# A change to a kernel

A Trainium2 kernel in Tile for eight cores. Each change is traced through the code before it is run; then its result is given, and at the end why.

## The inputs

From the reference program:

~~~python
kernel_name = 'mk_seq_postln_d1_jaxref_r4_db6922'
~~~

The reference program's inputs, by name, type and shape, before any split over the cores:

~~~text
L0_attn_x: bfloat16 [4, 1024, 256]
L0_attn_W_DQ: bfloat16 [256, 64]
L0_attn_W_UQ: bfloat16 [64, 256]
L0_attn_W_QR: bfloat16 [64, 128]
L0_attn_W_DKV: bfloat16 [256, 64]
L0_attn_W_UK: bfloat16 [64, 256]
L0_attn_W_UV: bfloat16 [64, 256]
L0_attn_W_KR: bfloat16 [256, 8]
L0_attn_W_O: bfloat16 [256, 256]
L0_ffn_Wg: bfloat16 [256, 8]
L0_ffn_W1: bfloat16 [8, 256, 512]
L0_ffn_b1: bfloat16 [8, 512]
L0_ffn_W2: bfloat16 [8, 512, 256]
L0_ffn_b2: bfloat16 [8, 256]
~~~

## The kernel

This version passes the check below.

~~~python
import math
import ml_dtypes
import numpy as np
from concourse import bass, mybir
BF = mybir.dt.bfloat16
F32 = mybir.dt.float32
ACTF = mybir.ActivationFunctionType
ALU = mybir.AluOpType
S, D, H, E, F = 1024, 256, 16, 8, 512
NQ = S // 2
EPS = 1e-5
CSC = 1.0 / math.sqrt(24.0)
def input_shard_spec():
    return {"L0_attn_x": (("core_a", "core_b"), None, None)}
def _tables():
    bf = ml_dtypes.bfloat16
    inv = np.repeat(10000.0 ** (-np.arange(0, 8, 2) / 8.0), 2)
    place, krp = np.zeros((128, 4, 128)), np.zeros((128, 128))
    for d in range(8):
        for h in range(H):
            place[h * 8 + d, h // 4, 32 * (h % 4) + 16 + d] = 1.0
        for j in range(4):
            krp[d, 32 * j + 16 + d] = krp[8 + d, 32 * j + 16 + d] = 1.0
    cst = np.concatenate([np.eye(128), place.reshape(128, -1), krp], 1)
    p = np.arange(128)[:, None]
    i = np.arange(64)[None, :]
    tabs = []
    for par in range(2):
        m = np.where(p < 64, i >= p, (i >= p - 64) if par else (i > p - 64)).astype(float)
        cols = [m]
        for c in range(4):
            il = np.arange(64)
            tok = []
            for r in range(2):
                kb = 2 * c + r
                tok += [2 * (64 * kb + il) + par, 2 * (64 * kb + il) + 1 - par]
            ang = np.concatenate(tok)[None] * inv[:, None]
            kt = np.zeros((128, 256))
            kt[0:8], kt[8:16] = np.cos(ang), np.sin(ang)
            aq = (2 * (128 * c + np.arange(128)) + par)[None] * np.tile(inv, 16)[:, None]
            cols += [kt, np.cos(aq), np.sin(aq)]
        tabs.append(np.concatenate(cols, 1))
    return cst.astype(bf), np.stack(tabs).astype(bf)
LAT = {"PE": 200.0, "ACT": 170.0, "DVE": 155.0, "POOL": 160.0, "SP": 1900.0, "IN": 0.0}
class Buf:
    def __init__(self, cls, shape, dtype, name):
        self.cls, self.shape, self.dtype, self.name = (cls,) if isinstance(cls, str) else cls, shape, dtype, name
        self.ops, self.slot, self.tile, self.left = [], None, None, 0
    def __getitem__(self, k):
        return self.tile[k]
class Plan:
    def __init__(self, slots, pools, start):
        self.start, self.slots, self.pools = start, slots, pools
        self.ops, self.lw, self.rd = [], {}, {}
    def buf(self, cls, shape, dtype, name):
        return Buf(cls, shape, dtype, name)
    def op(self, key, alts, r=(), w=(), at=0.0, until=math.inf):
        o = dict(key=key, alts=alts, at=at, until=until, deps=set(), bufs=[], done=None, i=len(self.ops))
        for x in r:
            o["deps"] |= {(p, 1) for p in self.lw.get(x, ())}
        for x in w:
            o["deps"] |= {(p, 1) for p in self.lw.get(x, ())} | {(p, 0) for p in self.rd.get(x, ())}
        for x in w:
            self.lw[x], self.rd[x] = [o["i"]], []
        for x in r:
            self.rd.setdefault(x, []).append(o["i"])
        for x in list(r) + list(w):
            if isinstance(x, Buf) and x not in o["bufs"]:
                o["bufs"].append(x)
                x.left += 1
        self.ops.append(o)
        return o["i"]
    def run(self):
        engs = ("PE", "ACT", "DVE", "POOL", "SP", "IN")
        free = {e: self.start.get(e, 0.0) for e in engs}
        slot_at = {c: [0.0] * n for c, n in self.slots.items()}
        todo = sorted(self.ops, key=lambda o: (o["key"], o["i"]))
        ops, order, t = self.ops, [], 0.0
        def ready(o, eng):
            v = o["at"]
            for p, raw in o["deps"]:
                q = ops[p]
                if q["done"] is None:
                    return None
                v = max(v, q["done"] + (LAT[q["eng"]] if q["eng"] != eng else (130.0 if raw and eng in ("DVE", "ACT", "POOL") else 0.0)))
            for b in o["bufs"]:
                if b.slot is None:
                    v = max(v, min(min(slot_at[c]) for c in b.cls))
            return v
        while todo:
            nxt, placed = math.inf, False
            for o in [o for o in todo if o["until"] <= t]:
                todo.remove(o)
                for b in o["bufs"]:
                    b.left -= 1
                    if b.left == 0 and b.slot is not None:
                        slot_at[b.slot[0]][b.slot[1]] = t
            for o in todo:
                if any(ops[p]["done"] is None for p, _ in o["deps"]):
                    continue
                best = None
                for eng, ns, fn in o["alts"]:
                    v = max(ready(o, eng), free[eng])
                    if v <= t:
                        best = (eng, ns, fn)
                        break
                    nxt = min(nxt, v)
                if best is None:
                    continue
                eng, ns, fn = best
                for b in o["bufs"]:
                    if b.slot is None:
                        b.slot = min(((c, s) for c in b.cls for s in range(len(slot_at[c]))), key=lambda cs: slot_at[cs[0]][cs[1]])
                        slot_at[b.slot[0]][b.slot[1]] = math.inf
                o["eng"], o["start"], o["done"], o["fn"] = eng, t, t + ns, fn
                free[eng] = t + ns
                for b in o["bufs"]:
                    b.left -= 1
                    if b.left == 0:
                        slot_at[b.slot[0]][b.slot[1]] = t + ns + LAT[eng]
                order.append(o)
                todo.remove(o)
                placed = True
                break
            if not placed:
                if nxt is math.inf:
                    raise RuntimeError("no schedule: %s" % todo[0]["key"])
                t = nxt
        self.end = max(o["done"] for o in order)
        for o in order:
            for b in o["bufs"]:
                if b.tile is None:
                    b.tile = self.pools[b.slot[0]].tile(b.shape, b.dtype, tag="%s%d" % b.slot, bufs=1, name=b.name)
            o["fn"]()
def mm(n):
    return max(26.0, n * 0.513 + 2.5)
def act(n):
    return 50 + 0.833 * n
def dv(n, rate=1):
    return (62 + n / rate) / 0.96
def kernel(tc, ins, outs):
    nc = tc.nc
    out = outs[0]
    cst_np, tab_np = _tables()
    cst_d = nc.inline_tensor(cst_np, name="kcst")
    tab_d = nc.inline_tensor(tab_np, name="ktab")
    pid = nc.sync.partition_id()
    par = pid % 2
    x = ins["L0_attn_x"]
    ET = mybir.EngineType
    V_, A_, G_, T_ = nc.vector, nc.scalar, nc.gpsimd, nc.tensor
    with (
        tc.sbuf_pool(name="w", bufs=1) as wp,
        tc.sbuf_pool(name="work", bufs=2) as kp,
        tc.psum_pool(name="ps", bufs=1) as ps_,
        tc.manual_schedule(engines={ET.PE, ET.Activation, ET.DVE, ET.Pool, ET.SP}),
    ):
        def W(shape, name, dt=BF):
            return wp.tile(shape, dt, name=name)
        xo, xh = W([128, 4, D], "xo"), W([128, 4, D], "xh")
        xv = x[0, :, :].rearrange("(t p two) d -> two p t d", two=2, p=128)
        tab = W([128, tab_np.shape[2]], "tab")
        mask = tab[:, 0:64]
        def ld_x(a, b):
            nc.sync.dma_start(out=xo[:, a:b], in_=xv[bass.ds(par, 1), :, a:b, :])
            nc.sync.dma_start(out=xh[:, a:b], in_=xv[bass.ds(1 - par, 1), :, a:b, :])
        ld_x(0, 1)
        nc.sync.dma_start(out=tab[:, 0:576], in_=tab_d[bass.ds(par, 1), :, 0:576])
        cst = W([128, cst_np.shape[1]], "cst")
        ident = cst[:, 0:128]
        placeq = [cst[:, 128 + 128 * g : 256 + 128 * g] for g in range(4)]
        placek = cst[:, 640:768]
        wdq = W([128, 2, 128], "wdq")
        wkv = W([128, 2, 128], "wkv")
        wuv = W([128, 256], "wuv")
        wq = W([128, H, 32], "wq")
        wqr = W([128, 2, 128], "wqr")
        wk = W([128, H, 32], "wk")
        nc.scalar.dma_start(out=cst[:, 0:128], in_=cst_d[:, 0:128])
        zt = W([128, 512], "zt")
        V_.memset(zt[:], 0.0)
        V_.memset(wdq[:, :, 64:128], 0.0)
        V_.memset(wkv[:, :, 0:64], 0.0)
        V_.memset(wqr[64:128], 0.0)
        V_.memset(wq[:], 0.0)
        V_.memset(wk[:], 0.0)
        nc.scalar.dma_start(out=wdq[:, :, 0:64], in_=ins["L0_attn_W_DQ"][:, :].rearrange("(k p) n -> p k n", p=128))
        nc.scalar.dma_start(out=wkv[:, :, 64:128], in_=ins["L0_attn_W_DKV"][:, :].rearrange("(k p) n -> p k n", p=128))
        nc.gpsimd.dma_start(out=wkv[:, :, 0:8], in_=ins["L0_attn_W_KR"][:, :].rearrange("(k p) n -> p k n", p=128))
        nc.gpsimd.dma_start(out=wqr[0:64, 0, :], in_=ins["L0_attn_W_QR"][:, :])
        nc.gpsimd.dma_start(out=wq[0:64, :, 0:16], in_=ins["L0_attn_W_UQ"][:, :].rearrange("c (h d) -> c h d", d=16))
        nc.gpsimd.dma_start(out=wk[64:128, :, 0:16], in_=ins["L0_attn_W_UK"][:, :].rearrange("c (h d) -> c h d", d=16))
        nc.scalar.dma_start(out=cst[:, 128:], in_=cst_d[:, 128:])
        nc.scalar.dma_start(out=wuv[64:128, :], in_=ins["L0_attn_W_UV"][:, :])
        QT = [W([128, 4, 128], "QT%d" % t) for t in range(4)]
        KT = [W([128, 4, 256], "KT%d" % c) for c in range(4)]
        V = [W([128, 2, H, 17], "V%d" % c) for c in range(4)]
        G_.memset(wuv[0:64, :], 0.0)
        fixed = {"PZ": [W([128, 2, 512], "PZ%d" % i) for i in range(6)], "csK": [W([128, 256], "csK%d" % i) for i in range(2)]}
        for i in range(2):
            V_.memset(fixed["csK"][i][0:64], 0.0)
        for c in range(4):
            G_.memset(V[c][:, :, :, 16:17], 1.0)
        for i in range(6):
            G_.memset(fixed["PZ"][i][:, :, 0:64], 0.0)
        wo = W([128, 2, D], "wo")
        wg = W([128, 2, E], "wg")
        b1r = W([32, 128], "b1r")
        b2s = W([128, D], "b2s")
        w1 = [W([128, 2, 2, F], "w1_%d" % i) for i in range(4)]
        w2 = [W([128, 2, 4, D], "w2_%d" % i) for i in range(4)]
        ld_x(1, 2)
        nc.sync.dma_start(out=tab[:, 576:], in_=tab_d[bass.ds(par, 1), :, 576:])
        ld_x(2, 4)
        nc.sync.dma_start(out=wo[:], in_=ins["L0_attn_W_O"][:, :].rearrange("(k p) n -> p k n", p=128))
        nc.sync.dma_start(out=wg[:], in_=ins["L0_ffn_Wg"][:, :].rearrange("(k p) n -> p k n", p=128))
        nc.sync.dma_start(out=b1r[:], in_=ins["L0_ffn_b1"][:, :].rearrange("e (t p) -> (e t) p", p=128))
        G_.memset(b2s[:], 0.0)
        nc.sync.dma_start(out=b2s[0:8, :], in_=ins["L0_ffn_b2"][:, :])
        for i in range(4):
            e = 2 * i
            nc.sync.dma_start(out=w1[i][:], in_=ins["L0_ffn_W1"][e : e + 2, :, :].rearrange("e (k p) f -> p e k f", p=128))
            nc.sync.dma_start(out=w2[i][:], in_=ins["L0_ffn_W2"][e : e + 2, :, :].rearrange("e (k p) f -> p e k f", p=128))
        iota8 = W([128, 8], "iota8", F32)
        for e in range(E):
            G_.memset(iota8[:, e : e + 1], float(e))
        nhalf = W([128, 1], "nhalf", F32)
        G_.memset(nhalf[:], -0.5)
        pbp = [W([128, 128], "pbp%d" % t) for t in range(4)]
        for t in range(4):
            G_.memset(pbp[t][:], 0.0)
        slots = {"xsc": 2, "xP": 2, "xPT": 2, "PZ": 6, "csK": 2, "S": 1, "O": 1, "Y": 1, "M": 2}
        for nm, n in (("P", 8), ("xT", 2), ("csQ", 2), ("r1", 2), ("rk", 2), ("rq", 2), ("hs", 6)):
            slots[nm] = n
        for nm, n in (("at", 2), ("aT", 2), ("sml", 8), ("pT", 2)):
            slots[nm] = n
        class Fixed:
            def tile(self, shape, dtype, tag, bufs, name):
                return fixed[tag[:-1]][int(tag[-1])]
        pools = {c: (ps_ if c in ("S", "O", "Y", "M") else Fixed() if c in fixed else kp) for c in slots}
        slots["ix"] = 2
        pools["ix"] = kp
        cur = [Plan(slots, pools, {"POOL": 6500.0, "DVE": 2200.0, "ACT": 3600.0})]
        def op(*a, **k):
            return cur[0].op(*a, **k)
        def buf(*a):
            return cur[0].buf(*a)
        def pe(key, ns, fn, r=(), w=(), at=0.0):
            return op(key, [("PE", ns, fn)], r, w, at)
        def dve(key, ns, fn, r=(), w=(), at=0.0):
            return op(key, [("DVE", ns, fn)], r, w, at)
        def land(name, ns):
            op(-1, [("IN", 0.0, lambda: None)], (), [name], at=ns)
        for nm, ns in (("id", 3600), ("wdq", 4300), ("x0", 4800), ("wkv", 4700), ("wqr", 4600), ("tab0", 5600), ("wq", 5400), ("wk", 6200)):
            land(nm, ns)
        for nm, ns in (("place", 6000), ("wuv", 6000), ("x1", 7200), ("tab1", 8500), ("x2", 9500), ("x3", 9500), ("wo", 10500), ("wg", 10500)):
            land(nm, ns)
        for nm, ns in (("b1r", 11000), ("b2", 11500)):
            land(nm, ns)
        for i in range(4):
            land("w1_%d" % i, 14000 + 3200 * i)
            land("w2_%d" % i, 15600 + 3200 * i)
        wu = buf("Y", [128, 512], F32, "wu")
        for i in range(9):
            pe(-1000, 427, lambda: T_.matmul(wu[:], zt[:, 0:128], zt[:], start=True, stop=True), [], [wu], at=700)
        for i in range(120):
            op(
                1e9,
                [("PE", mm(256), lambda: T_.matmul(wu[:, 0:256], zt[:, 0:128], zt[:, 0:256], start=True, stop=True))],
                [],
                [wu],
                until=17000.0,
            )
        def rot_q():
            V_.tensor_scalar_mul(wqr[0:64, 1, 0::2], wqr[0:64, 0, 1::2], -1.0)
            V_.tensor_copy(wqr[0:64, 1, 1::2], wqr[0:64, 0, 0::2])
        def rot_k():
            V_.tensor_scalar_mul(wkv[:, :, 8:16:2], wkv[:, :, 1:8:2], -1.0)
            V_.tensor_copy(wkv[:, :, 9:16:2], wkv[:, :, 0:8:2])
        def place_k():
            V_.tensor_copy(
                wk[0:16].rearrange("c (g j) d -> c g (j d)", g=4), placek[0:16].unsqueeze(1).to_broadcast([16, 4, 128])
            )
        dve(-1, 160, rot_k, ["wkv"], ["wkv"])
        dve(-1, 160, rot_q, ["wqr"], ["wqr"])
        dve(-1, 200, place_k, ["wk", "place"], ["wk"])
        base = [0, 4, 8, 16, 24]
        def copy_op(key, n, o, i, r, w, first="DVE"):
            alts = [("DVE", dv(n), lambda: V_.tensor_copy(o(), i())), ("ACT", act(n), lambda: A_.copy(o(), i()))]
            op(key, alts if first == "DVE" else alts[::-1], r, w)
        def chunk(c):
            key = 10 * (base[c] - 7) if c else -100
            tb = tab[:, 64 + 512 * c : 64 + 512 * c + 512]
            tk = "tab0" if c == 0 else "tab1"
            xT = [buf("xT", [128, 2, 2, 64], BF, "xT%d" % k) for k in range(2)]
            for k in range(2):
                tp = buf("M", [128, 2, 128], BF, "tp")
                def tr(k=k, tp=tp):
                    for hf, src in ((0, xo), (1, xh)):
                        T_.transpose(tp[:, hf, :], src[:, c, k * 128 : (k + 1) * 128], ident)
                pe(key, 2 * mm(128), tr, ["x%d" % c, "id"], [tp])
                copy_op(
                    key,
                    256,
                    lambda k=k: xT[k][:].rearrange("p r h i -> p h r i"),
                    lambda tp=tp: tp[:].rearrange("p h (r i) -> p h r i", i=64),
                    [tp],
                    [xT[k]],
                )
            def xf(k):
                return xT[k][:].rearrange("p r h i -> p (r h i)")
            cp = buf("M", [128, 256], F32, "cp")
            def f_c():
                for k in range(2):
                    T_.matmul(cp[:], wkv[:, k, :], xf(k), start=k == 0, stop=k == 1)
            pe(key, 2 * mm(256), f_c, [xT[0], xT[1], "wkv"], [cp])
            qc = buf("M", [128, 128], F32, "qc")
            def f_qc():
                for k in range(2):
                    T_.matmul(qc[:].rearrange("p (r i) -> p r i", i=64), wdq[:, k, :], xT[k][:, :, 0, :], start=k == 0, stop=k == 1)
            pe(key, 2 * mm(128), f_qc, [xT[0], xT[1], "wdq"], [qc])
            csK = buf("csK", [128, 256], BF, "csK")
            dve(key, dv(256), lambda: V_.tensor_mul(csK[0:16], cp[0:16], tb[0:16, 0:256]), [cp, tk], [csK])
            copy_op(key, 256, lambda: csK[64:128], lambda: cp[64:128], [cp], ["csk%d" % c, csK], "ACT")
            csQ = buf("csQ", [128, 128], BF, "csQ")
            copy_op(key, 128, lambda: csQ[:], lambda: qc[:], [qc], [csQ])
            qp = buf("M", [128, 2, 128], F32, "qp")
            def f_qr():
                for i in range(2):
                    T_.matmul(qp[:, i], wqr[:, i, :], csQ[:], start=True, stop=True)
            pe(key, 2 * mm(128), f_qr, [csQ, "wqr"], [qp])
            r1 = buf("r1", [128, 2, 128], BF, "r1")
            rq = buf("rq", [128, 128], BF, "rq")
            dve(key, dv(256), lambda: V_.tensor_mul(r1[:], qp[:], tb[:, 256:512].rearrange("p (a b) -> p a b", a=2)), [qp, tk], [r1])
            dve(key, dv(128, 2), lambda: V_.tensor_add(rq[:], r1[:, 0], r1[:, 1]), [r1], [rq])
            for gp in range(2):
                kq = key + gp
                qg = buf("M", [128, 2, 128], F32, "qg")
                def f_q(gp=gp, qg=qg):
                    for i in range(2):
                        g = 2 * gp + i
                        T_.matmul(qg[:, i], wq[:, 4 * g : 4 * g + 4, :].rearrange("c h d -> c (h d)"), csQ[:], start=True, stop=False)
                        T_.matmul(qg[:, i], placeq[g], rq[:], start=False, stop=True)
                pe(kq, 4 * mm(128), f_q, [csQ, rq, "wq", "place"], [qg])
                copy_op(kq, 256, lambda gp=gp: QT[c][:, 2 * gp : 2 * gp + 2, :], lambda qg=qg: qg[:], [qg], ["QT%d.%d" % (c, gp)], "ACT")
                kp_ = buf("M", [128, 2, 256], F32, "kps")
                def f_k(gp=gp, kp_=kp_):
                    for i in range(2):
                        g = 2 * gp + i
                        T_.matmul(kp_[:, i], wk[:, 4 * g : 4 * g + 4, :].rearrange("c h d -> c (h d)"), csK[:], start=True, stop=True)
                pe(kq, 2 * mm(256), f_k, [csK, "wk"], [kp_])
                copy_op(kq, 512, lambda gp=gp: KT[c][:, 2 * gp : 2 * gp + 2, :], lambda kp_=kp_: kp_[:], [kp_], ["KT%d.%d" % (c, gp)])
            vps = buf("M", [128, 2, 256], F32, "vps")
            def f_v():
                for r in range(2):
                    T_.matmul(vps[:, r], csK[:, 128 * r : 128 * r + 128], wuv[:], start=True, stop=True)
            pe(key + 2, 2 * mm(256), f_v, [csK, "wuv"], [vps])
            copy_op(
                key + 2,
                512,
                lambda: V[c][:, :, :, 0:16],
                lambda: vps[:].rearrange("p r (h d) -> p r h d", d=16),
                [vps],
                ["V%d" % c],
            )
        b1t = W([128, 32], "b1t", F32)
        b1p = buf("M", [128, 32], BF, "b1p")
        pe(60, 130, lambda: T_.transpose(b1p[:], b1r[:], cst[0:32, 0:32]), ["b1r", "id"], [b1p])
        dve(60, dv(32), lambda: V_.tensor_copy(b1t[:], b1p[:]), [b1p], ["b1t"])
        ost = {}
        def attention(t):
            n_all = 16 * (2 * t + 2)
            cnt = [0]
            o = buf("O", [128, H, 17], F32, "o_ps")
            ost[t] = o
            full = list(range(2 * t))
            groups = [full[:2]] + ([full[2:]] if t > 1 else [])
            steps = [(g, first, kbs) for first, kbs in enumerate(groups) for g in range(4)]
            for si, (g, later, kbs) in enumerate(steps):
                key = 10 * (base[t] + si)
                if later:
                    segs = [(kb, 128 * i, 128 * i, 0) for i, kb in enumerate(kbs)]
                    lo, hi = 0, 128 * len(kbs)
                else:
                    segs = [(2 * t + 1, 0, 64, 64), (2 * t, 128, 128, 0)] + [(kb, 256 + 128 * i, 256 + 128 * i, 0) for i, kb in enumerate(kbs)]
                    lo, hi = 64, 256 + 128 * len(kbs)
                s = buf("S", [128, 4, 512], F32, "s_ps")
                def qk(s=s, segs=segs, g=g):
                    for kb, p0, c0, q0 in segs:
                        kc = 128 * (kb % 2)
                        for j in range(4):
                            r = slice(32 * j, 32 * j + 32)
                            T_.matmul(
                                s[:, j, c0 : c0 + 128 - q0], KT[kb // 2][r, g, kc : kc + 128], QT[t][r, g, q0:128], start=True, stop=True
                            )
                pe(
                    key,
                    220 + (hi - lo) * 0.513,
                    qk,
                    ["KT%d.%d" % (ck, g // 2) for ck in sorted({kb // 2 for kb, _, _, _ in segs})] + ["QT%d.%d" % (t, g // 2)],
                    [s],
                )
                for hf in range(2):
                    P = buf("P" if later else "PZ", [128, 2, 512], BF, "P")
                    op(
                        key,
                        [
                            (
                                "ACT",
                                act(2 * (hi - lo)),
                                lambda s=s, P=P, hf=hf, lo=lo, hi=hi: A_.activation(
                                    P[:, :, lo:hi], s[:, 2 * hf : 2 * hf + 2, lo:hi], ACTF.Exp, scale=CSC
                                ),
                            )
                        ],
                        [s],
                        [P],
                    )
                    if not later:
                        def mk(eng, P=P):
                            seg = P[:, :, 64:192].rearrange("p j (a b) -> p j a b", b=64)
                            eng.tensor_mul(seg, seg, mask.unsqueeze(1).unsqueeze(1).to_broadcast([128, 2, 2, 64]))
                        al = [("DVE", dv(256, 2), lambda f=mk: f(V_))]
                        if t:
                            al = [("POOL", 640, lambda f=mk: f(G_))] + al
                        op(key, al, [P, "tab0"], [P])
                    def pv(P=P, segs=segs, g=g, hf=hf):
                        for kb, p0, c0, q0 in segs:
                            for i in range(2):
                                h = 4 * g + 2 * hf + i
                                T_.matmul(
                                    o[:, h, :],
                                    P[:, i, p0 : p0 + 128],
                                    V[kb // 2][:, kb % 2, h, :],
                                    start=cnt[0] == 0,
                                    stop=cnt[0] == n_all - 1,
                                    skip_group_check=True,
                                )
                                cnt[0] += 1
                    pe(key, 27.0 * 2 * len(segs), pv, [P] + ["V%d" % ck for ck in sorted({kb // 2 for kb, _, _, _ in segs})], [o])
        def ln(key, dst, src, r, w, g):
            sm = buf("sml", [128, 16], F32, "lnsm")
            dve(key, dv(256), lambda: V_.bn_stats(sm[:, 0:6], src()), r, [sm])
            dve(key, 75, lambda: V_.bn_aggr(sm[:, 6:8], sm[:, 0:6]), [sm], [sm])
            dve(key, 70, lambda: V_.tensor_scalar_add(sm[:, 8:9], sm[:, 7:8], EPS), [sm], [sm])
            op(key, [("POOL", 460, lambda: G_.tensor_tensor(sm[:, 9:10], sm[:, 8:9], nhalf[:], ALU.pow))], [sm], [sm])
            dve(key, dv(256), lambda: V_.tensor_scalar(dst(), src(), sm[:, 6:7], sm[:, 9:10], ALU.subtract, ALU.mult), [sm] + r, w)
        x1 = [W([128, D], "x1_%d" % t) for t in range(4)]
        x1T = [W([128, 2, n], "x1T%d" % i) for i, n in enumerate((256, 128, 128))]
        pb = [W([128, 8], "pb%d" % t, F32) for t in range(4)]
        acc = [W([128, D], "acc%d" % t, F32) for t in range(4)]
        xT_of = {0: (0, 0), 1: (0, 128), 2: (1, 0), 3: (2, 0)}
        okb = W([128, 4, H], "okb")
        ones = W([128, 128], "ones")
        G_.memset(ones[:], 1.0)
        lim = W([128, 4], "lim", F32)
        G_.iota(lim[:], pattern=[[256, 4]], base=2, channel_multiplier=2, allow_small_or_imprecise_dtypes=True)
        dve(50, 100, lambda: V_.reciprocal(lim[:], lim[:]), [], ["lim"], 16000)
        dve(50, 200, lambda: V_.tensor_scalar_mul(lim[:], lim[:], 5000.0), ["lim"], ["lim"])
        def post(t, routed=True, check=True):
            key = 10 * base[t + 1] - 5
            o = ost[t]
            sm = buf("sml", [128, 72], F32, "sm")
            rd = sm
            at = buf("at", [128, H, 16], BF, "at")
            dve(key, 165, lambda: V_.reciprocal(sm[:, 0:16].unsqueeze(2), o[:, :, 16:17]), [o], [sm])
            dve(
                key,
                dv(256),
                lambda: V_.tensor_mul(at[:], o[:, :, 0:16], sm[:, 0:16].unsqueeze(2).to_broadcast([128, H, 16])),
                [o, sm],
                [at],
            )
            if check:
                dve(key + 1, 80, lambda: V_.tensor_scalar(sm[:, 16:32], sm[:, 0:16], 1e-7, None, ALU.is_ge), [sm], [sm])
                dve(
                    key + 1,
                    80,
                    lambda: V_.scalar_tensor_tensor(okb[:, t, :], sm[:, 0:16], lim[:, t : t + 1], sm[:, 16:32], ALU.is_le, ALU.mult),
                    [sm, "lim"],
                    ["ok%d" % t],
                )
            ap = buf("M", [128, 2, 128], BF, "aT_ps")
            def f_t():
                atf = at[:].rearrange("p h d -> p (h d)")
                for k in range(2):
                    T_.transpose(ap[:, k, :], atf[:, 128 * k : 128 * k + 128], ident)
            pe(key, 2 * mm(128), f_t, [at], [ap])
            aT = buf("aT", [128, 2, 128], BF, "aT")
            copy_op(key, 256, lambda: aT[:], lambda: ap[:], [ap], [aT])
            wps = buf("M", [128, 256], F32, "w_ps")
            def f_wo():
                T_.matmul(wps[:], ident, xo[:, t, :], start=True, stop=False)
                for k in range(2):
                    T_.matmul(wps[:], aT[:, k, :], wo[:, k, :], start=False, stop=k == 1)
            pe(key, 3 * mm(256), f_wo, [aT, "wo"], [wps])
            ln(key, lambda: x1[t][:], lambda: wps[:], [wps], ["x1_%d" % t], None)
            xt = buf("M", [128, 2, 128], BF, "xt_ps")
            def f_xt():
                for k in range(2):
                    T_.transpose(xt[:, k, :], x1[t][:, 128 * k : 128 * k + 128], ident)
            pe(key, 2 * mm(128), f_xt, ["x1_%d" % t], [xt])
            ui, uo = xT_of[t]
            copy_op(key, 256, lambda: x1T[ui][:, :, uo : uo + 128], lambda: xt[:], [xt], ["x1T%d" % t])
            if routed:
                route(t)
        def route(t):
            key = 10 * base[t + 1] - 5
            ui, uo = xT_of[t]
            lps = buf("M", [128, 8], F32, "l_ps")
            def f_l():
                for k in range(2):
                    T_.matmul(lps[:], x1T[ui][:, k, uo : uo + 128], wg[:, k, :], start=k == 0, stop=k == 1)
            key += 2
            pe(key, 60, f_l, ["x1T%d" % t, "wg"], [lps])
            sr = buf("sml", [128, 64], F32, "sr")
            lg, mx, ixf, ex, m1 = (sr_ for sr_ in (slice(0, 8), slice(8, 16), slice(24, 32), slice(32, 40), slice(40, 48)))
            ixb = buf("ix", [128, 8], mybir.dt.uint32, "ixb")
            def f1():
                V_.tensor_copy(sr[:, lg], lps[:])
            def f2():
                V_.max(sr[:, mx], sr[:, lg])
            def f3():
                V_.tensor_scalar_mul(sr[:, 48:49], sr[:, 8:9], -1.0)
            def f4():
                A_.activation(sr[:, ex], sr[:, lg], ACTF.Exp, bias=sr[:, 48:49], accum_out=sr[:, 49:50])
            def f5():
                V_.max_index(ixb[:], sr[:, mx], sr[:, lg])
            def f6():
                V_.tensor_copy(sr[:, ixf], ixb[:])
            def f7():
                V_.tensor_scalar(sr[:, m1], iota8[:], sr[:, 24:25], None, ALU.is_equal)
            def f8():
                V_.scalar_tensor_tensor(sr[:, m1], iota8[:], sr[:, 25:26], sr[:, m1], ALU.is_equal, ALU.add)
            def f9():
                V_.reciprocal(sr[:, 50:51], sr[:, 49:50])
            def f10():
                V_.scalar_tensor_tensor(pb[t][:], sr[:, ex], sr[:, 50:51], sr[:, m1], ALU.mult, ALU.mult)
            def f11():
                V_.tensor_copy(pbp[t][:, 0:8], pb[t][:])
            dve(key, 80, f1, [lps], [sr])
            dve(key, 80, f2, [sr], [sr])
            dve(key, 80, f3, [sr], ["nm%d" % t, sr])
            dve(key, 80, f5, [sr], [ixb])
            op(key, [("ACT", 100, f4)], [sr], [sr])
            dve(key, 80, f6, [ixb], [sr])
            dve(key, 130, f7, [sr], [sr])
            dve(key, 130, f8, [sr], [sr])
            dve(key, 80, f9, [sr], [sr])
            dve(key, 130, f10, [sr], ["pb%d" % t])
            dve(key, 80, f11, ["pb%d" % t], ["pbp%d" % t])
            key += 1
            pt = buf("M", [128, 128], BF, "pt_ps")
            pT = buf("pT", [128, 128], BF, "pT")
            pe(key, mm(128), lambda: T_.transpose(pt[:], pbp[t][:], ident), ["pbp%d" % t], [pt])
            copy_op(key, 128, lambda: pT[:], lambda: pt[:], [pt], [pT])
            bps = buf("M", [128, 256], F32, "b_ps")
            pe(key, mm(256), lambda: T_.matmul(bps[:], pT[:], b2s[:], start=True, stop=True), [pT, "b2"], [bps])
            dve(key, dv(256), lambda: V_.tensor_add(acc[t][:], bps[:], x1[t][:]), [bps, "x1_%d" % t], ["acc%d" % t])
        def moe(ui, tiles, key):
            nt, n = len(tiles), 128 * len(tiles)
            hb = {}
            def first(e):
                for f0 in (0, 2):
                    h = buf(("M", "S") if ui == 2 else "M", [128, 2, n], F32, "h_ps")
                    hs = buf("hs", [128, 2, n], BF, "hs")
                    hb[e, f0] = hs
                    def f_w1(h=h, f0=f0):
                        for i in range(2):
                            for k in range(2):
                                T_.matmul(
                                    h[:, i],
                                    w1[e // 2][:, e % 2, k, 128 * (f0 + i) : 128 * (f0 + i) + 128],
                                    x1T[ui][:, k, :],
                                    start=k == 0,
                                    stop=k == 1,
                                )
                    def ev(is_act, h=h, hs=hs, f0=f0):
                        for i in range(2):
                            b = b1t[:, 4 * e + f0 + i : 4 * e + f0 + i + 1]
                            if is_act:
                                A_.activation(hs[:, i], h[:, i], ACTF.Relu, bias=b)
                            else:
                                V_.tensor_scalar(hs[:, i], h[:, i], b, 0.0, ALU.add, ALU.max)
                    k_ = key + 10 * e
                    pe(k_, 4 * mm(n), f_w1, ["x1T%d" % t for t in tiles] + ["w1_%d" % (e // 2)], [h])
                    op(
                        k_,
                        [("ACT", 2 * act(n), lambda f=ev: f(True)), ("DVE", 2 * dv(n), lambda f=ev: f(False))],
                        [h, "b1t"],
                        [hs],
                    )
            def second(e):
                k_ = key + 10 * e + 1
                for i, t in enumerate(tiles):
                    y = buf(("Y", "S") if ui else "Y", [128, 256], F32, "y_ps")
                    def f_w2(y=y, i=i):
                        for f in range(4):
                            T_.matmul(y[:], hb[e, f // 2 * 2][:, f % 2, 128 * i : 128 * i + 128], w2[e // 2][:, e % 2, f, :], start=f == 0, stop=f == 3)
                    def f_a(y=y, t=t):
                        V_.scalar_tensor_tensor(acc[t][:], y[:], pb[t][:, e : e + 1], acc[t][:], ALU.mult, ALU.add)
                    pe(k_, 4 * mm(256), f_w2, [hb[e, 0], hb[e, 2], "w2_%d" % (e // 2)], [y])
                    dve(k_ - 5, dv(256) + 60, f_a, [y, "pb%d" % t, "acc%d" % t], ["acc%d" % t])
            first(0)
            for e in range(E):
                if e + 1 < E:
                    first(e + 1)
                second(e)
            obs = obt[ui]
            for i, t in enumerate(tiles):
                ln(key + 90, lambda i=i: obs[:, i, :], lambda t=t: acc[t][:], ["acc%d" % t], ["ob%d.%d" % (ui, i)], None)
        unit = ([0, 1], [2], [3])
        obt = [W([128, len(u), 256], "ob%d" % i) for i, u in enumerate(unit)]
        evt = [W([128, 8, len(u) * 256], "ev%d" % i) for i, u in enumerate(unit)]
        evt2 = [W([128, 8, len(u) * 256], "ex%d" % i) for i, u in enumerate(unit)]
        def send(ui, evt=evt):
            tiles, ev_t, obs = unit[ui], evt[ui], obt[ui]
            nt = len(tiles)
            def f():
                with tc.collective(replica_groups=[list(range(8))], shared_outs=[ev_t[:]], sems=1) as cc:
                    (rv,) = cc.sems
                    inc = cc.remote_dma_broadcast_einops(
                        ev_t[:], obs[:].rearrange("p a b -> p (a b)"), remote_sem=rv, repeat="R p f -> S p R f"
                    )
                    cc.wait_inc(rv, inc, acquire=[ev_t[:]])
                for i, t in enumerate(tiles):
                    o = out[:, :, :].rearrange("b (t p two) d -> t p b two d", t=4, p=128, two=2)[t]
                    src = ev_t[:, :, 256 * i : 256 * i + 256].rearrange("p (b two) d -> p b two d", two=2)
                    if nt == 2:
                        for two in range(2):
                            nc.sync.dma_start(out=o[:, :, two], in_=src[:, :, two])
                    elif ui == 2:
                        nc.sync.dma_start(out=o[:, 0:2], in_=src[:, 0:2])
                        nc.scalar.dma_start(out=o[:, 2:4], in_=src[:, 2:4])
                    else:
                        nc.sync.dma_start(out=o, in_=src)
            op(1500 + ui, [("POOL", 1500, f)], ["ob%d.%d" % (ui, i) for i in range(nt)], ["sent%d" % ui])
        mskn, mska = W([128, 2, 128], "mskn"), W([128, 2, 128], "mska", F32)
        def exact_masks():
            m2 = buf("P", [128, 2, 64], BF, "m2")
            mp = buf("M", [128, 128], BF, "mp")
            def f1():
                for i in range(2):
                    V_.tensor_copy(m2[:, i, :], mask)
            def f2():
                V_.memset(mskn[:, 0, :], 1.0)
                V_.memset(mskn[:, 1, :], 0.0)
                V_.tensor_copy(mskn[0:64, 0, :], mp[0:64])
                V_.tensor_copy(mskn[64:128, 1, :], mp[64:128])
                V_.tensor_scalar(mska[:], mskn[:], -1.0, 30000.0, ALU.add, ALU.mult)
            dve(0, 400, f1, [], [m2])
            pe(0, 100, lambda: T_.transpose(mp[:], m2[:].rearrange("p a b -> p (a b)"), ident), [m2], [mp])
            dve(0, 800, f2, [mp], ["mskn"])
        def attention_exact(t):
            nk = 256 * (t + 1)
            o = buf("O", [128, H, 17], F32, "o_ps")
            ost[t] = o
            for h in range(H):
                g, r = h // 4, slice(32 * (h % 4), 32 * (h % 4) + 32)
                s = buf("S", [128, 1024], F32, "s_ps")
                def f_s(s=s, g=g, r=r):
                    for c in range(t + 1):
                        T_.matmul(s[:, 256 * c : 256 * c + 256], QT[t][r, g, :], KT[c][r, g, :], start=True, stop=True)
                pe(0, 600, f_s, [], [s])
                sc = buf("xsc", [128, 1024], F32, "xsc")
                P = buf("xP", [128, 1024], BF, "xP")
                sm = buf("sml", [128, 4], F32, "xm")
                def f_v(s=s, sc=sc, sm=sm):
                    V_.tensor_scalar(sc[:, 0:nk], s[:, 0:nk], 80.0, -80.0, ALU.min, ALU.max)
                    last = sc[:, nk - 256 : nk].rearrange("p (r k) -> p r k", r=2)
                    V_.tensor_mul(last, last, mskn[:])
                    V_.tensor_add(last, last, mska[:])
                    V_.reduce_max(sm[:, 0:1], sc[:, 0:nk], mybir.AxisListType.X)
                    V_.tensor_scalar_mul(sm[:, 1:2], sm[:, 0:1], -CSC)
                dve(0, 3000, f_v, [s, "mskn"], [sc, sm])
                op(
                    0,
                    [("ACT", 900, lambda P=P, sc=sc, sm=sm: A_.activation(P[:, 0:nk], sc[:, 0:nk], ACTF.Exp, scale=CSC, bias=sm[:, 1:2]))],
                    [sc, sm],
                    [P],
                )
                tp = buf("Y", [128, 8, 128], BF, "xtp")
                PT = buf("xPT", [128, 8, 128], BF, "xPT")
                def f_t(P=P, tp=tp):
                    for kb in range(2 * t + 2):
                        T_.transpose(tp[:, kb, :], P[:, 128 * kb : 128 * kb + 128], ident)
                def f_o(PT=PT, h=h):
                    for kb in range(2 * t + 2):
                        T_.matmul(
                            o[:, h, :],
                            PT[:, kb, :],
                            V[kb // 2][:, kb % 2, h, :],
                            start=h == 0 and kb == 0,
                            stop=h == H - 1 and kb == 2 * t + 1,
                            skip_group_check=True,
                        )
                pe(0, 500, f_t, [P], [tp])
                dve(0, 600, lambda PT=PT, tp=tp: V_.tensor_copy(PT[:, 0 : 2 * t + 2], tp[:, 0 : 2 * t + 2]), [tp], [PT])
                pe(0, 250, f_o, [PT], [o])
        for c in range(4):
            chunk(c)
        for t in range(4):
            attention(t)
            post(t)
        moe(0, [0, 1], 1000)
        moe(1, [2], 1200)
        moe(2, [3], 1400)
        for ui in range(3):
            send(ui)
        flag = W([128, 4], "flag", mybir.dt.int32)
        fmine, fall = W([128, 2], "fmine"), W([128, 8, 2], "fall")
        fsm = W([128, 2], "fsm", F32)
        def f_flag():
            V_.tensor_reduce(fsm[:], okb[:].rearrange("p (a t) h -> p a (t h)", a=2), mybir.AxisListType.X, ALU.add)
            V_.tensor_copy(fmine[:], fsm[:])
        def f_send():
            with tc.collective(replica_groups=[list(range(8))], shared_outs=[fall[:]], sems=1) as cc:
                (rv,) = cc.sems
                inc = cc.remote_dma_broadcast_einops(fall[:], fmine[:], remote_sem=rv, repeat="R p f -> S p R f")
                cc.wait_inc(rv, inc, acquire=[fall[:]])
        dve(1390, 250, f_flag, ["ok%d" % t for t in range(4)], ["fmine"])
        op(1390, [("POOL", 1500, f_send)], ["fmine"], ["fsent"])
        op(1390, [("IN", 4500, lambda: None)], ["fsent"], ["fall"])
        fps = buf(("M", "S"), [128, 16], F32, "fps")
        pe(1395, 60, lambda: T_.matmul(fps[:], ones[:], fall[:].rearrange("p r f -> p (r f)"), start=True, stop=True), ["fall"], [fps])
        fs2 = buf("sml", [128, 4], F32, "fs2")
        dve(1395, 130, lambda: V_.reduce_sum(fs2[:, 0:1], fps[:], mybir.AxisListType.X), [fps], [fs2])
        dve(1395, 80, lambda: V_.tensor_scalar(flag[:, 0:1], fs2[:, 0:1], -1.0, 65536.0, ALU.mult, ALU.add), [fs2], ["flag"])
        regs = {}
        def f_load():
            regs["bad"] = nc.values_load(
                flag[0:1, 0:1], min_val=0, max_val=65536, skip_runtime_bounds_check_because="65536 minus a count of at most 65536 ones"
            )
        op(1395, [("IN", 100, f_load)], ["flag"], ["bad"], at=0)
        cur[0].run()
        with tc.If(regs["bad"] > 0):
            cur[0] = Plan(slots, pools, {})
            exact_masks()
            for t in range(4):
                attention_exact(t)
                post(t, check=False)
            moe(0, [0, 1], 1000)
            moe(1, [2], 1200)
            moe(2, [3], 1400)
            for ui in range(3):
                send(ui, evt2)
            cur[0].run()
~~~

## The check

Each version is built for the chip and then run in the instruction-level simulator with its race detector on. The run must end, and the outputs must be finite and agree with the reference within bounds. A version can fail by a data race, a semaphore race, a deadlock, NaN or inf, wrong values, a read of memory that it has not written, or a refusal by the build. The simulator fills memory that was never written with NaN and refuses most reads of bytes that still belong to an earlier tile. Tile gives a tile its slot at its first write; tiles of one tag take their slots in the order in which the code first writes them, while other ready work may be reordered; a deadlock over slots is found when the kernel is built.

## Change 1, to the kernel above

~~~diff
--- before.py
+++ after.py
@@ -49,8 +49,8 @@
     def __getitem__(self, k):
         return self.tile[k]
 class Plan:
-    def __init__(self, slots, pools, start):
-        self.start, self.slots, self.pools = start, slots, pools
+    def __init__(self, slots, pools, late, start):
+        self.start, self.slots, self.pools, self.late = start, slots, pools, late
         self.ops, self.lw, self.rd = [], {}, {}
     def buf(self, cls, shape, dtype, name):
         return Buf(cls, shape, dtype, name)
@@ -73,7 +73,19 @@
     def run(self):
         engs = ("PE", "ACT", "DVE", "POOL", "SP", "IN")
         free = {e: self.start.get(e, 0.0) for e in engs}
-        slot_at = {c: [0.0] * n for c, n in self.slots.items()}
+        slot_at = {c: [math.inf if c in self.late else 0.0] * n for c, n in self.slots.items()}
+        users = {}
+        for o in self.ops:
+            for b in o["bufs"]:
+                for c in b.cls:
+                    users.setdefault(c, set()).add(id(b))
+        def release(b, at):
+            slot_at[b.slot[0]][b.slot[1]] = at
+            for c in b.cls:
+                users[c].discard(id(b))
+                for lc, src in self.late.items():
+                    if src == c and not users[c]:
+                        slot_at[lc] = [at] * self.slots[lc]
         todo = sorted(self.ops, key=lambda o: (o["key"], o["i"]))
         ops, order, t = self.ops, [], 0.0
         def ready(o, eng):
@@ -94,7 +106,7 @@
                 for b in o["bufs"]:
                     b.left -= 1
                     if b.left == 0 and b.slot is not None:
-                        slot_at[b.slot[0]][b.slot[1]] = t
+                        release(b, t)
             for o in todo:
                 if any(ops[p]["done"] is None for p, _ in o["deps"]):
                     continue
@@ -117,7 +129,7 @@
                 for b in o["bufs"]:
                     b.left -= 1
                     if b.left == 0:
-                        slot_at[b.slot[0]][b.slot[1]] = t + ns + LAT[eng]
+                        release(b, t + ns + LAT[eng])
                 order.append(o)
                 todo.remove(o)
                 placed = True
@@ -238,9 +250,20 @@
             def tile(self, shape, dtype, tag, bufs, name):
                 return fixed[tag[:-1]][int(tag[-1])]
         pools = {c: (ps_ if c in ("S", "O", "Y", "M") else Fixed() if c in fixed else kp) for c in slots}
+        slots["T"] = 4
+        tail = {}
+        class Tail:
+            def tile(self, shape, dtype, tag, bufs, name):
+                if "t" not in tail:
+                    tail["t"] = ps_.tile([128, 4, 512], F32, tag="S0", bufs=1, name="tail")
+                n = math.prod(shape[1:])
+                v = tail["t"][:, int(tag[-1]), 0:n]
+                return v.rearrange("p (a b) -> p a b", a=shape[1]) if len(shape) == 3 else v
+        pools["T"] = Tail()
         slots["ix"] = 2
         pools["ix"] = kp
-        cur = [Plan(slots, pools, {"POOL": 6500.0, "DVE": 2200.0, "ACT": 3600.0})]
+        late = {"T": "S"}
+        cur = [Plan(slots, pools, late, {"POOL": 6500.0, "DVE": 2200.0, "ACT": 3600.0})]
         def op(*a, **k):
             return cur[0].op(*a, **k)
         def buf(*a):
@@ -562,7 +585,7 @@
             hb = {}
             def first(e):
                 for f0 in (0, 2):
-                    h = buf(("M", "S") if ui == 2 else "M", [128, 2, n], F32, "h_ps")
+                    h = buf(("M", "T"), [128, 2, n], F32, "h_ps")
                     hs = buf("hs", [128, 2, n], BF, "hs")
                     hb[e, f0] = hs
                     def f_w1(h=h, f0=f0):
@@ -593,7 +616,7 @@
             def second(e):
                 k_ = key + 10 * e + 1
                 for i, t in enumerate(tiles):
-                    y = buf(("Y", "S") if ui else "Y", [128, 256], F32, "y_ps")
+                    y = buf(("Y", "T"), [128, 256], F32, "y_ps")
                     def f_w2(y=y, i=i):
                         for f in range(4):
                             T_.matmul(y[:], hb[e, f // 2 * 2][:, f % 2, 128 * i : 128 * i + 128], w2[e // 2][:, e % 2, f, :], start=f == 0, stop=f == 3)
@@ -721,7 +744,7 @@
         dve(1390, 250, f_flag, ["ok%d" % t for t in range(4)], ["fmine"])
         op(1390, [("POOL", 1500, f_send)], ["fmine"], ["fsent"])
         op(1390, [("IN", 4500, lambda: None)], ["fsent"], ["fall"])
-        fps = buf(("M", "S"), [128, 16], F32, "fps")
+        fps = buf("M", [128, 16], F32, "fps")
         pe(1395, 60, lambda: T_.matmul(fps[:], ones[:], fall[:].rearrange("p r f -> p (r f)"), start=True, stop=True), ["fall"], [fps])
         fs2 = buf("sml", [128, 4], F32, "fs2")
         dve(1395, 130, lambda: V_.reduce_sum(fs2[:, 0:1], fps[:], mybir.AxisListType.X), [fps], [fs2])
@@ -734,7 +757,7 @@
         op(1395, [("IN", 100, f_load)], ["flag"], ["bad"], at=0)
         cur[0].run()
         with tc.If(regs["bad"] > 0):
-            cur[0] = Plan(slots, pools, {})
+            cur[0] = Plan(slots, pools, late, {})
             exact_masks()
             for t in range(4):
                 attention_exact(t)
~~~

### Trace

1. The hunks in the diff's order.
 - `Plan.__init__` takes `late` and stores it.
 - `run`: slots of classes in `late` start at `math.inf`. `users` maps each class to the ids of its bufs. `release` frees a slot and opens a late class when its source class has no users left.
 - Both places where a slot was freed now call `release`.
 - `slots["T"] = 4`, a dict `tail`, and a class `Tail` whose `tile()` makes one `[128, 4, 512]` F32 PSUM tile with tag "S0" and hands out quarter views. `late = {"T": "S"}`; the first `Plan` gets it.
 - `h` becomes ("M","T") and `y` becomes ("Y","T") for all units; `fps` becomes "M" only.
 - The second `Plan`, inside `tc.If`, gets the same `slots`, `pools` and `late`.

2. PSUM space. S0 is 4*512*4 = 8192 bytes, 4 banks. O0 holds 16*17*4 = 1088 bytes, 1 bank; Y0 is 1 bank; M0 and M1 are 2 banks. The sum is 8 of 8 banks. `Tail.tile` asks for `tag="S0"`, and tiles of one tag share its `bufs` slots, so no bank is added. Space closes.

3. Can a T slot open while an S buf still lives in the first plan? S users are the `s_ps` bufs: 4 steps for t=0, 4 for t=1, 8 for t=2, 8 for t=3, so 24. `fps` no longer names S. `users["S"]` has 24 ids, and each `release` discards one. After the 24th, `slot_at[lc] = [at] * self.slots[lc]` sets four T slots to that time. No later release has "S" in its `cls`, so the reset never repeats over an occupied slot. The emission order then has every `s_ps` access before the first T view. This closes for the first plan.

4. Can the planner find no schedule? An `h` whose class T is at infinity takes `min` over M and T, so M alone serves it, and likewise Y for `y`. `nxt is math.inf` is reached only if nothing else can proceed. Attention needs S, O and PZ or P, none of which a waiting `h` holds. `fps` with M alone waits for an ordinary M release. The warm-up buf `wu` is class Y, and its removal by `until` calls `release(b, t)`, with `users["Y"]` present. This closes.

5. Views. For `h` with n=256, the shape [128,2,256] gives `n = 512`: one whole quarter, 2048 bytes, one bank. It is then `rearrange("p (a b) -> p a b", a=2)`. For n=128 it is 256 columns of one bank. `y` is [128,256], returned flat. Index j of the second dimension starts at j*2048 bytes, so no two T slots share a bank. Tags "T0" to "T3" give `int(tag[-1])` from 0 to 3. The views are indexed as `h[:, i]` and `y[:]`, which fit their ranks.

6. Accumulation. The two groups `h[:, 0]` and `h[:, 1]` lie in one bank, each with `start=k == 0`. The PSUM page of the Trainium skill says a second `first_mm` clears the bits of the whole bank but not its data. Here the first group has issued both its matmuls before the second begins, and nothing accumulates into it again. This closes.

7. Reuse of a T slot within the first plan. All views belong to one tile, so an overwrite of quarter j after its reader is a dependency inside that tile, which Tile tracks by its access history. The tail's first write must wait for the last `s_ps` tile's readers (the Exp activations), all emitted earlier. This closes.

8. Lifetime across the two plans. `tail` is a dict in `kernel`, outside both plans, and `Tail.tile` creates only under `if "t" not in tail`. In the first plan some T buf fills it: unit 2 comes after `post(3)`, hence after the last S release, and T's slots then carry earlier times than recently used M or Y slots, so `min` picks T. Nothing clears the dict before the second plan. Question: what holds tag S0 when the second plan begins?

9. In the second plan, `attention_exact` makes `s = buf("S", [128, 1024], F32, "s_ps")`. Its pool is `ps_`, tag "S0", `bufs=1`, a new tile for each of 4*16 = 64 heads. The first one's first write is `T_.matmul(s[:, 256 * c : ...])` for t=0, h=0. It needs the single S0 slot, and the tile before it on that tag is the tail. So that write needs the tail's release, which depends on all the tail's accessors.

10. Does the tail have accessors after that point? The second plan's `moe` uses ("M","T") and ("Y","T"). T opens once the 64th `s_ps` is released. For unit 2, `first(0)` needs x1T3, which comes from `post(3)`, which needs the `o_ps` of t=3, filled after head 15's `xtp` transpose and copy. T's time is the end of head 15's `f_v` plus latency. The single Y slot was last freed later, by the `xtp` copy of that same head. So the first `y` of unit 2 finds T earlier unless `h` bufs have already taken T. Either way T is used.

11. That use calls `Tail.tile`, finds "t" present and returns a view of the first plan's tile. The tail therefore has matmul writes and ACT or DVE reads inside the `If`, after the 64 exact score tiles in code order. The first exact `s_ps` write waits for the tail's release. The release waits for unit 2's matmuls, which need x1T3, which needs the exact scores of t=3. This is a cycle over slot S0.

12. Does the untaken branch hide it? `regs["bad"] > 0` is a runtime test, but the branch body is traced and scheduled at build. The cycle lies in slot assignment, not in executed data. The `If` cannot be scheduled past it: `manual_schedule` keeps PE in the written order, and the data dependence forbids reordering anyway.

13. In the version before, each ("M","S") or ("Y","S") buf called `ps_.tile` anew, so every tile's accessors ended before the next S0 tile was written. The caching is what changes that. `fixed` also caches, but those are separate `W` tiles that share no tag.

14. Weighing. The first plan's use of the tail looks sound in space, banks, views and order. The certain fault is the cached tail, touched again in the second plan after 64 new tiles were asked of its only slot. A less likely form is an access to a tile already taken over, if its release came before the later uses. With releases that depend on all accessors, the forecast is a slot deadlock found while the kernel is built.

Verdict before the run: it deadlocks (chance of passing: 4 in 100).

### Result

The version deadlocked.

~~~text
concourse.bass_interp.DeadlockException: Deadlock detected!
Tile s_ps_2098 (needed by I-2099, InstMatmult from kernel.py::686) is waiting for a slot of tag 'S0' of pool 'ps' (bufs=1); all of that tag's slots are held by tail_1746.
If the tiles on a line above must be live at the same time, raise bufs= for their tag or give some of them another tag.
Core 0, ins I-2101, InstMatmult from kernel.py::675 deadlocked waiting for instruction I-2099, InstMatmult from kernel.py::686 to start in instruction I-2101
Core 0, ins I-2104, InstTensorCopy from kernel.py::671 deadlocked waiting for instruction I-2101, InstMatmult from kernel.py::675 to complete in instruction I-2104
Core 0, ins I-2105, InstTensorCopy from kernel.py::672 deadlocked waiting for instruction I-2101, InstMatmult from kernel.py::675 to complete in instruction I-2105
Core 0, ins I-2105, InstTensorCopy from kernel.py::672 deadlocked waiting for instruction I-2104, InstTensorCopy from kernel.py::671 to start in instruction I-2105
Core 0, ins I-2106, InstTensorScalarPtr from kernel.py::673 deadlocked waiting for instruction I-2104, InstTensorCopy from kernel.py::671 to complete in instruction I-2106
Core 0, ins I-2106, InstTensorScalarPtr from kernel.py::673 deadlocked waiting for instruction I-2105, InstTensorCopy from kernel.py::672 to complete in instruction I-2106
Core 0, ins I-2109, InstTensorScalarPtr from kernel.py::692 deadlocked waiting for instruction I-2099, InstMatmult from kernel.py::686 to complete in instruction I-2109
Core 0, ins I-2109, InstTensorScalarPtr from kernel.py::692 deadlocked waiting for instruction I-2106, InstTensorScalarPtr from kernel.py::673 to start in instruction I-2109
Core 0, ins I-2110, InstTensorTensor from kernel.py::694 deadlocked waiting for instruction I-2104, InstTensorCopy from kernel.py::671 to complete in instruction I-2110
Core 0, ins I-2110, InstTensorTensor from kernels/tile_own_9d3b8cd9
~~~

## Trying a fix

Steps 8 to 11 found this fault: `s_ps_2098`, needed by I-2099 at line 686, waits for the only slot of 'S0', held by `tail_1746`, which `tail["t"]` carries into the second plan. The repair must make a fresh tail there, so the dict is cleared before that plan.

~~~diff
--- before.py
+++ after.py
@@ -758,4 +758,5 @@
         cur[0].run()
         with tc.If(regs["bad"] > 0):
+            tail.clear()
             cur[0] = Plan(slots, pools, late, {})
             exact_masks()
~~~

The first tail keeps only first-plan accessors and can give S0 up. The second is made after all 64 exact score tiles, because T opens only at their last release. PSUM stays at 8 of 8 banks, and no view of the old tail is used later. The remaining risk is a race or a slot fault in the new emission order that the build failure hid; the planner's order makes that unlikely. Chance of passing: 90 in 100.

The patched version passed the check.

The run confirms that one `tail.clear()` is enough for this check: the build ends and the race detector reports nothing. The result does not say whether the body of the `If` was executed, so for that body it shows the build and not necessarily the values. The patched version was not run on a chip. The patch cures the fault. It keeps the change whole, with T offered to all three MoE units in both plans, and adds only a second tail tile on tag S0. It shows no other place to mend.

## Why change 1 failed

The case turns on Tile's release rule: a tile gives up its slot only after all its accessors, and an access through a view of it counts as one. A tile cached past the next allocation on a one-slot tag therefore blocks that allocation for as long as the code still uses it. Before the change each buffer of class S had its own `ps_.tile` call, so the accessors of one tile ended before the next was written.

On a chip. The build stops while the instructions are being ordered, so no program exists and nothing reaches a chip.

The trace in hindsight. Steps 8 to 11 decided it. Step 8 is unsupported in "T's slots then carry earlier times than recently used M or Y slots, so `min` picks T" as the ground for unit 2 filling the tail: `h` is ("M","T") and `y` is ("Y","T") for all three units, so MoE work of an earlier unit, planned after T opens, can create it first and move those times. The conclusion that some T buf fills it stands: the message shows that the first plan created the tail. `moe` alone names class T, so the second-plan access that holds it is a MoE view; the message does not say which. Step 10 repeats the slip in "The single Y slot was last freed later, by the `xtp` copy of that same head": the `y` bufs of units 0 and 1 also use Y and carry lower keys than unit 2, so the last release of Y may be theirs. Its conclusion that T is used stands.

To carry over. When a helper caches a tile of a one-slot tag, check that no use of the cached tile comes after the first write of a later tile of that tag, since such a use keeps the slot from being released.
